# Fused pre-LayerNorm graph-attention layer: hand-synchronised five-engine pipeline over 32 batches, with fp16 hi/lo split matmuls and a factored leaky-ReLU softmax

A Trainium2 kernel in raw Bass, reviewed for correctness before it was run.

## The reference

~~~python
import numpy as np
import jax
import jax.numpy as jnp
def _softmax(x, axis=-1):
    return jax.nn.softmax(x, axis=axis)
def _gelu(x):
    return jax.nn.gelu(x, approximate=True)
def _silu(x):
    return jax.nn.silu(x)
def _sigmoid(x):
    return jax.nn.sigmoid(x)
def _layernorm(x, axis=-1, eps=1e-5):
    m = jnp.mean(x, axis=axis, keepdims=True)
    v = jnp.var(x, axis=axis, keepdims=True)
    return (x - m) / jnp.sqrt(v + eps)
def _scatter_add(tgt, idx, src, axis=0):
    return tgt.at[idx].add(src)
def _segment_sum(src, seg, n):
    return jax.ops.segment_sum(src, seg, n)
kernel_name = 'mk_adj_preln_d1_adj_1024_ce7db2'
def setup_inputs(seed: int = 0):
    np.random.seed(seed)
    _w = jnp.asarray
    def _rec_inputs():
        import jax
        import jax.numpy as jnp
        _gk = jax.random.key(seed)
        x = -0.0003929 + 0.9999 * jax.random.normal(jax.random.fold_in(_gk, 1), (32, 512, 1024), jnp.float32)
        _w = (1.0 + jnp.arange(512, dtype=jnp.float32)) ** -0.5
        _w = _w / _w.mean()
        _pij = jnp.clip(0.0078125 * _w[:, None] * _w[None, :], 0.0, 1.0)
        _a = jax.random.uniform(jax.random.fold_in(_gk, 2), (512, 512)) < _pij
        _a = jnp.logical_or(_a, jnp.swapaxes(_a, -1, -2))
        _a = jnp.logical_or(_a, jnp.eye(512, dtype=bool))
        _af = _a.astype(jnp.float32)
        _af = _af * jax.random.uniform(jax.random.fold_in(_gk, 3), (512, 512), jnp.float32, 0.05, 0.198159)
        adj = _af
        return x, adj
    x, adj = _rec_inputs()
    def _L0_gnn_setup():
        import jax, jax.numpy as jnp
        import numpy as np
        NEG_SLOPE = 0.01
        key = jax.random.key(seed)
        k1, k2, k3, k4, k5 = jax.random.split(key, 5)
        B, C, N, O = (32, 512, 1024, 512)
        x = jax.random.normal(k1, (B, C, N), dtype=jnp.float32)
        wq = jax.random.normal(k2, (C,), dtype=jnp.float32) * (1.0 / np.sqrt(C))
        wk = jax.random.normal(k3, (C,), dtype=jnp.float32) * (1.0 / np.sqrt(C))
        wm = jax.random.normal(k4, (O, C), dtype=jnp.float32) * (1.0 / np.sqrt(C))
        bm = jax.random.normal(k5, (O,), dtype=jnp.float32) * 0.01
        return {'x': x, 'wq': wq, 'wk': wk, 'wm': wm, 'bm': bm}
    _L0_gnn_all = _L0_gnn_setup()
    _L0_gnn_in = {k: v for k, v in _L0_gnn_all.items() if k in ('wq', 'wk', 'bm', )}
    del _L0_gnn_all
    return {
        "x": x,
        "adj": adj,
        "L0_gnn_wq": _L0_gnn_in["wq"],
        "L0_gnn_wk": _L0_gnn_in["wk"],
        "L0_gnn_bm": _L0_gnn_in["bm"],
    }
def reference(x, adj, L0_gnn_wq, L0_gnn_wk, L0_gnn_bm):
    import jax
    import jax.numpy as jnp
    def _L0_gnn_ref(x, wq, wk, wm, bm):
        import jax, jax.numpy as jnp
        import numpy as np
        NEG_SLOPE = 0.01
        q = jnp.einsum('c,bcn->bn', wq, x)
        k = jnp.einsum('c,bcn->bn', wk, x)
        scores = q[:, None, :] + k[:, :, None]
        scores = jnp.where(scores > 0, scores, NEG_SLOPE * scores)
        att = jax.nn.softmax(scores, axis=-1)
        agg = jnp.einsum('bcn,bmn->bcm', x, att)
        out = jnp.einsum('oc,bcm->bom', wm, agg) + bm[None, :, None]
        return jax.nn.relu(out)
    h = jnp.maximum(_layernorm(x, axis=-1), 0.0)
    x = x + _L0_gnn_ref(h, L0_gnn_wq, L0_gnn_wk, adj, L0_gnn_bm)
    return x
_drawn_inputs = setup_inputs
def setup_inputs(seed=0):
    import zlib
    import numpy as np
    out = dict(_drawn_inputs(seed))
    spreads = {}
    factors = {'L0_gnn_wq': 8.0, 'L0_gnn_wk': 8.0, 'L0_gnn_bm': 6.631}
    for name, (base, spread) in spreads.items():
        noise = np.random.default_rng([zlib.crc32(name.encode()), seed]).standard_normal(out[name].shape)
        drawn = base * np.exp(spread * noise) if base else spread * noise
        out[name] = jnp.asarray(drawn.astype(out[name].dtype))
    for name, factor in factors.items():
        out[name] = (out[name] * factor).astype(out[name].dtype)
    return out
~~~

## The kernel

A first version; none has passed the check yet.

The kernel normalises each batch, forms q and k, and builds the softmax numerator as the maximum of two rank-one products of exponentials, so only four short columns per tile pass through Exp. It applies the weight before aggregation, carries fp16 high and low parts of h, v and p for near-fp32 accuracy, and divides by the denominator after the second matmul. Each engine runs its own program with counting semaphores. The next batch's normalisation, projections and numerators overlap the current batch's eight output units, and a loop over batch pairs keeps buffer parity static.

~~~python
from contextlib import ExitStack
import concourse.bass as bass
from concourse import mybir
F32 = mybir.dt.float32
F16 = mybir.dt.float16
I32 = mybir.dt.int32
ALU = mybir.AluOpType
ACT = mybir.ActivationFunctionType
AX = mybir.AxisListType
P = 128
H_SCALE = 2.0 ** 10
P_SCALE = 2.0 ** 15
V_BITS = 2.0 ** 9
Q_BITS = 2.0 ** 12
EPS = 1e-5
LEAK = 0.01
NEWTON = 3
def gnn_layer(nc, x, adj, wq, wk, bm, out):
    B, C, N = x.shape
    O = adj.shape[0]
    CT, NT, OT = C // P, N // P, O // P
    HALF = N // 2
    MT = HALF // P
    U = 2 * OT
    G = 2 * NT
    assert C == O == 512 and HALF == 512 and B % 2 == 0
    PAIRS = B // 2 - 1
    with ExitStack() as ctx:
        def sb(name, shape, dt=F32):
            return ctx.enter_context(nc.sbuf_tensor(name, shape, dt))
        def bank(name):
            return ctx.enter_context(nc.psum_tensor(name, [P, 512], F32))
        def sem(name):
            return ctx.enter_context(nc.semaphore(name))
        xs = sb("xs", [P, 2, CT, N])
        h_hi = sb("h_hi", [P, 2, CT, N], F16)
        h_lo = sb("h_lo", [P, 2, CT, N], F16)
        h32 = sb("h32", [P, 2, N])
        v_hi = sb("v_hi", [P, NT, O], F16)
        v_lo = sb("v_lo", [P, NT, O], F16)
        p_hi = sb("p_hi", [P, 2, NT, HALF], F16)
        p_lo = sb("p_lo", [P, 2, NT, HALF], F16)
        p32 = sb("p32", [P, 4, HALF])
        leak32 = sb("leak32", [P, 4, HALF])
        psum_n = sb("psum_n", [P, 2, HALF])
        rden = sb("rden", [P, 2, HALF])
        z = sb("z", [P, 2, HALF])
        res = sb("res", [P, U, HALF])
        wmT_hi = sb("wmT_hi", [P, CT, O], F16)
        wmT_lo = sb("wmT_lo", [P, CT, O], F16)
        wqk = sb("wqk", [P, CT, 4], F16)
        ident = sb("ident", [P, P])
        ones = sb("ones", [P, 1])
        bias_o = sb("bias_o", [P, OT])
        unscale_o = sb("unscale_o", [P, OT])
        unscale_q = sb("unscale_q", [P, 2])
        wm_nat = xs[:, 1, :, 0:C]
        wqk_row = res[:, 0:2, :]
        scrap = res[:, 2:8, :]
        wqk_col = sb("wqk_col", [P, 2, CT])
        rows = sb("rows", [P, OT + 2])
        pow2 = sb("pow2", [P, OT + 2])
        inv2 = sb("inv2", [P, OT + 2])
        stats = sb("stats", [P, CT, 2, 6])
        moments = sb("moments", [P, CT, 2])
        var_eps = sb("var_eps", [P, CT])
        rstd = sb("rstd", [P, CT])
        half_y2 = sb("half_y2", [P, CT])
        t_y = sb("t_y", [P, CT])
        ln_scale = sb("ln_scale", [P, 2, CT])
        ln_shift = sb("ln_shift", [P, 2, CT])
        qk4 = sb("qk4", [P, NT, 4])
        qk = sb("qk", [P, 2, NT])
        qs = sb("qs", [P, 2, NT])
        qmax_p = sb("qmax_p", [P, 1])
        qmax = sb("qmax", [P, 1])
        zcol = sb("zcol", [P, NT])
        earg = sb("earg", [P, 4, NT])
        ecol = sb("ecol", [P, 4, NT])
        AB = sb("AB", [P, 2, NT])
        rcol = sb("rcol", [P, 2, MT])
        acc = [bank("acc0"), bank("acc1")]
        vps = [bank("vps0"), bank("vps1")]
        a_ps, b_ps, r_ps = bank("a_ps"), bank("b_ps"), bank("r_ps")
        small = bank("small")
        qk_ps = small[:, 0:4 * NT].rearrange("p (t j) -> p t j", j=4)
        den_ps = small[:, 64:64 + 2 * MT].rearrange("p (h t) -> p h t", h=2)
        qmax_ps = small[:, 128:256]
        s_w = sem("weights_loaded")
        s_wx = sem("x1_may_load")
        s_x = [[sem(f"x_loaded_{j}_{c}") for c in range(CT)] for j in range(2)]
        s_id = sem("constants_ready")
        s_abs = sem("abs_sums")
        s_su = sem("setup_vector")
        s_wt = sem("wmT_transposed")
        s_wh = sem("wmT_hi_ready")
        s_wl = sem("wmT_lo_ready")
        s_ln = sem("ln_chain")
        s_h32 = sem("h32_ready")
        s_hlo = sem("h_split")
        s_qk = sem("qk_done")
        s_qc = sem("q_chain")
        s_qmT = sem("qmax_spread")
        s_exp = sem("exponentials")
        s_bc = sem("ab_spread")
        s_lk = sem("leak_ready")
        s_p = sem("numerator_ready")
        s_phi = sem("p_hi_ready")
        s_plo = sem("p_lo_ready")
        s_sum = sem("numerator_summed")
        s_den = sem("denominator")
        s_rc = sem("reciprocal")
        s_rT = sem("reciprocal_spread")
        s_rd = sem("rden_ready")
        s_v = sem("v_psum_done")
        s_vhi = sem("v_hi_ready")
        s_vlo = [sem(f"v_split_{i}") for i in range(2)]
        s_acc = sem("unit_accumulated")
        s_z = [sem(f"z_ready_{i}") for i in range(2)]
        s_y = [sem(f"relu_done_{i}") for i in range(2)]
        s_add = sem("unit_finished")
        s_st = [sem(f"stored_{k}") for k in range(U)]
        def nxt(b, by=1):
            j = b[1] + by
            return (b[0] + j // 2, j % 2)
        def cnt(b, per, n):
            return b[0] * (2 * per) + (b[1] * per + n)
        first = (0, 0)
        def is_first(b):
            return isinstance(b[0], int) and b == first
        LN_OPS = 3 + 3 * NEWTON + 2 + 1
        Q_OPS = 12
        block = ctx.enter_context(nc.Block())
        @block.sync
        def _(sp):
            def load_x(b, c, bb=None):
                src = x[bb if bb is not None else b[0] * 2 + b[1], c * P:(c + 1) * P, :]
                sp.dma_start(xs[:, b[1], c, :], src).then_inc(s_x[b[1]][c], 16)
            def store(b, k):
                hf, ot = divmod(k, OT)
                sp.wait_ge(s_add, cnt(b, U, k + 1))
                dst = out[b[0] * 2 + b[1], ot * P:(ot + 1) * P, hf * HALF:(hf + 1) * HALF]
                sp.dma_start(dst, res[:, k, :]).then_inc(s_st[k], 16)
            for c in range(CT):
                load_x(first, c)
            sp.dma_start(wm_nat, adj.rearrange("(t p) c -> p t c", p=P)).then_inc(s_w, 16)
            for i, w in enumerate((wq, wk)):
                sp.dma_start(wqk_row[:, i, :], w.partition_broadcast(P)).then_inc(s_w, 16)
                with nc.allow_non_contiguous_dma(reason="512 weights, once"):
                    sp.dma_start(wqk_col[:, i, :], w.rearrange("(t p) -> p t", p=P)).then_inc(s_w, 16)
            with nc.allow_non_contiguous_dma(reason="512 biases, once"):
                sp.dma_start(bias_o[:, :], bm.rearrange("(t p) -> p t", p=P)).then_inc(s_w, 16)
            sp.wait_ge(s_wx, 1)
            for c in range(CT):
                load_x((0, 1), c)
            def period(b, load):
                for k in range(U):
                    store(b, k)
                    if load and k >= OT:
                        load_x(nxt(b, 2), k - OT)
            with sp.Fori(0, PAIRS) as i:
                period((i, 0), True)
                period((i, 1), True)
            period((PAIRS, 0), False)
            period((PAIRS, 1), False)
            for k in range(U):
                sp.wait_ge(s_st[k], 16 * B)
        @block.tensor
        def _(pe):
            def transposed_weights():
                pe.wait_ge(s_id, 3)
                pe.wait_ge(s_su, 7)
                for ct in range(CT):
                    if ct >= 2:
                        pe.wait_ge(s_wl, ct)
                    for ot in range(OT):
                        mm = pe.transpose(vps[ct % 2][:, ot * P:(ot + 1) * P],
                                          wm_nat[:, ot, ct * P:(ct + 1) * P], ident[:, :])
                    mm.then_inc(s_wt, 1)
                pe.wait_ge(s_wl, CT + 1)
            def project_qk(b):
                pe.wait_ge(s_hlo, cnt(b, CT, CT))
                for nt in range(NT):
                    for ct in range(CT):
                        for part, hp in enumerate((h_hi, h_lo)):
                            mm = pe.matmul(qk_ps[:, nt, :], hp[:, b[1], ct, nt * P:(nt + 1) * P], wqk[:, ct, :],
                                           start=(ct == 0 and part == 0), stop=(ct == CT - 1 and part == 1))
                mm.then_inc(s_qk, 1)
            def spread_qmax(b):
                pe.wait_ge(s_qc, cnt(b, Q_OPS, 5))
                pe.transpose(qmax_ps, qmax_p[:, 0:1].to_broadcast([P, P]), ident[:, :]).then_inc(s_qmT, 1)
            def spread_ab(b, hf):
                pe.wait_ge(s_exp, cnt(b, 1, 1))
                pe.wait_ge(s_p, cnt(b, G, NT * hf))
                for which, dst in ((2, a_ps), (3, b_ps)):
                    for t in range(MT):
                        mt = hf * MT + t
                        mm = pe.transpose(dst[:, t * P:(t + 1) * P],
                                          ecol[:, which, mt:mt + 1].to_broadcast([P, P]), ident[:, :])
                mm.then_inc(s_bc, 1)
            def v_tile(b, nt):
                pe.wait_ge(s_vlo[nt % 2], cnt(b, NT // 2, nt // 2))
                ps, cols = vps[nt % 2], slice(nt * P, (nt + 1) * P)
                for ct in range(CT):
                    hi, lo = h_hi[:, b[1], ct, cols], h_lo[:, b[1], ct, cols]
                    pe.matmul(ps[:, :], hi, wmT_hi[:, ct, :], start=(ct == 0), stop=False)
                    pe.matmul(ps[:, :], hi, wmT_lo[:, ct, :], start=False, stop=False)
                    mm = pe.matmul(ps[:, :], lo, wmT_hi[:, ct, :], start=False, stop=(ct == CT - 1))
                mm.then_inc(s_v, 1)
            def unit(b, k):
                hf, ot = divmod(k, OT)
                if ot == 0:
                    pe.wait_ge(s_plo, cnt(b, G, NT * (hf + 1)))
                pe.wait_ge(s_z[k % 2], cnt(b, U // 2, k // 2))
                ps, cols = acc[k % 2], slice(ot * P, (ot + 1) * P)
                for nt in range(NT):
                    if k == 0:
                        pe.wait_ge(s_vlo[nt % 2], cnt(b, NT // 2, nt // 2 + 1))
                    pe.matmul(ps[:, :], v_hi[:, nt, cols], p_hi[:, hf, nt, :], start=(nt == 0), stop=False)
                    pe.matmul(ps[:, :], v_hi[:, nt, cols], p_lo[:, hf, nt, :], start=False, stop=False)
                    mm = pe.matmul(ps[:, :], v_lo[:, nt, cols], p_hi[:, hf, nt, :],
                                   start=False, stop=(nt == NT - 1))
                mm.then_inc(s_acc, 1)
            def denominator(b, hf):
                pe.wait_ge(s_sum, cnt(b, G - 2, (NT - 1) * (hf + 1)))
                for t in range(MT):
                    mm = pe.matmul(den_ps[:, hf, t:t + 1], psum_n[:, hf, t * P:(t + 1) * P], ones[:, :],
                                   start=True, stop=True)
                mm.then_inc(s_den, 1)
            def spread_reciprocal(b, hf):
                pe.wait_ge(s_rc, cnt(b, 2, hf + 1))
                for t in range(MT):
                    mm = pe.transpose(r_ps[:, t * P:(t + 1) * P],
                                      rcol[:, hf, t:t + 1].to_broadcast([P, P]), ident[:, :])
                mm.then_inc(s_rT, 1)
            def v_tiles(b):
                for nt in range(NT - 2):
                    v_tile(b, nt)
                spread_ab(b, 1)
                for nt in range(NT - 2, NT):
                    v_tile(b, nt)
            def period(b, more):
                denominator(b, 0)
                unit(b, 0)
                spread_reciprocal(b, 0)
                for k in range(1, OT):
                    unit(b, k)
                denominator(b, 1)
                unit(b, OT)
                spread_reciprocal(b, 1)
                if more:
                    project_qk(nxt(b))
                unit(b, OT + 1)
                if more:
                    spread_qmax(nxt(b))
                unit(b, OT + 2)
                if more:
                    spread_ab(nxt(b), 0)
                unit(b, OT + 3)
                if more:
                    v_tiles(nxt(b))
            transposed_weights()
            project_qk(first)
            spread_qmax(first)
            spread_ab(first, 0)
            v_tiles(first)
            with pe.Fori(0, PAIRS) as i:
                period((i, 0), True)
                period((i, 1), True)
            period((PAIRS, 0), True)
            period((PAIRS, 1), False)
        @block.scalar
        def _(act):
            def setup():
                act.wait_ge(s_w, 16 * 6)
                for ot in range(OT):
                    act.activation(scrap[:, ot, :], wm_nat[:, ot, :], ACT.Abs, accum_out=rows[:, ot:ot + 1]).then_inc(s_abs, 1)
                for i in range(2):
                    act.activation(scrap[:, OT + i, :], wqk_row[:, i, :], ACT.Abs,
                                   accum_out=rows[:, OT + i:OT + i + 1]).then_inc(s_abs, 1)
                for ct in range(CT):
                    act.wait_ge(s_wt, ct + 1)
                    act.activation(wmT_hi[:, ct, :], vps[ct % 2][:, :], ACT.Copy).then_inc(s_wh, 1)
            def normalise(b, ct):
                if ct == 0:
                    act.wait_ge(s_ln, cnt(b, LN_OPS, LN_OPS))
                    if not is_first(b):
                        act.wait_ge(s_v, cnt(b, NT, -NT))
                if not is_first(b) or ct >= 2:
                    act.wait_ge(s_hlo, cnt(b, CT, ct - 1))
                sc, sh = ln_scale[:, b[1], ct:ct + 1], ln_shift[:, b[1], ct:ct + 1]
                act.activation(h_hi[:, b[1], ct, :], xs[:, b[1], ct, :], ACT.Relu, bias=sh, scale=sc)
                act.activation(h32[:, ct % 2, :], xs[:, b[1], ct, :], ACT.Relu, bias=sh,
                               scale=sc).then_inc(s_h32, 1)
            def exponentials(b):
                act.wait_ge(s_qc, cnt(b, Q_OPS, 11))
                act.activation(ecol[:, :, :], earg[:, :, :], ACT.Exp).then_inc(s_exp, 1)
            def leak(b, t):
                hf, nt = divmod(t, NT)
                if nt == 0:
                    act.wait_ge(s_bc, cnt(b, 2, hf + 1))
                    act.wait_ge(s_qc, cnt(b, Q_OPS, 12))
                if not is_first(b) or t >= 4:
                    act.wait_ge(s_p, cnt(b, G, t - 3))
                act.activation(leak32[:, t % 4, :], b_ps[:, :], ACT.Copy,
                               scale=AB[:, 1, nt:nt + 1]).then_inc(s_lk, 1)
            def p_upper(b, t):
                hf, nt = divmod(t, NT)
                act.wait_ge(s_p, cnt(b, G, t + 1))
                if nt == 0 and not is_first(b):
                    act.wait_ge(s_acc, cnt(b, U, OT * (hf + 1) - U))
                act.activation(p_hi[:, hf, nt, :], p32[:, t % 4, :], ACT.Copy).then_inc(s_phi, 1)
            def v_upper(b, nt):
                act.wait_ge(s_v, cnt(b, NT, nt + 1))
                act.activation(v_hi[:, nt, :], vps[nt % 2][:, :], ACT.Copy,
                               scale=1.0 / H_SCALE).then_inc(s_vhi, 1)
            def relu(b, k):
                hf, ot = divmod(k, OT)
                act.wait_ge(s_z[k % 2], cnt(b, U // 2, k // 2 + 1))
                act.wait_ge(s_st[k], cnt(b, 16, 0))
                act.activation(res[:, k, :], z[:, k % 2, :], ACT.Relu, bias=bias_o[:, ot:ot + 1],
                               scale=unscale_o[:, ot:ot + 1]).then_inc(s_y[k % 2], 1)
            def copy_reciprocal(b, hf):
                act.wait_ge(s_rT, cnt(b, 2, hf + 1))
                act.activation(rden[:, hf, :], r_ps[:, :], ACT.Copy).then_inc(s_rd, 1)
            def numerator_pair(b, t, between=()):
                leak(b, t)
                leak(b, t + 1)
                for f in between:
                    f()
                p_upper(b, t)
                p_upper(b, t + 1)
            def v_slots(b, before):
                for m in range(NT // 2):
                    if m == 0:
                        before()
                    v_upper(b, 2 * m)
                    numerator_pair(b, 2 * m + 2, [lambda m=m: v_upper(b, 2 * m + 1)])
            def period(b, more):
                numerator_pair(b, NT + 2)
                copy_reciprocal(b, 0)
                relu(b, 0)
                numerator_pair(b, NT + 4)
                relu(b, 1)
                numerator_pair(b, NT + 6)
                if more:
                    normalise(nxt(b), 0)
                    normalise(nxt(b), 1)
                relu(b, 2)
                if more:
                    normalise(nxt(b), 2)
                    normalise(nxt(b), 3)
                relu(b, 3)
                copy_reciprocal(b, 1)
                relu(b, 4)
                if more:
                    exponentials(nxt(b))
                relu(b, 5)
                if more:
                    numerator_pair(nxt(b), 0)
                relu(b, 6)
                if more:
                    v_slots(nxt(b), lambda: relu(b, 7))
                else:
                    relu(b, 7)
            setup()
            for ct in range(CT):
                normalise(first, ct)
            exponentials(first)
            numerator_pair(first, 0)
            v_slots(first, lambda: None)
            with act.Fori(0, PAIRS) as i:
                period((i, 0), True)
                period((i, 1), True)
            period((PAIRS, 0), True)
            period((PAIRS, 1), False)
        @block.vector
        def _(dve):
            def setup():
                n = [0]
                def link(ins):
                    n[0] += 1
                    ins.then_inc(s_su, 1)
                    dve.wait_ge(s_su, n[0])
                dve.memset(ones[:, :], 1.0).then_inc(s_id, 1)
                dve.wait_ge(s_abs, OT + 2)
                link(dve.tensor_scalar(rows[:, :], rows[:, :], 1e-25, 1e30, ALU.max, ALU.min))
                link(dve.tensor_scalar(pow2[:, :].bitcast(I32), rows[:, :].bitcast(I32), 0x7F800000, None,
                                       ALU.bitwise_and))
                link(dve.reciprocal(inv2[:, :], pow2[:, :]))
                for ot in range(OT):
                    ins = dve.tensor_scalar(wm_nat[:, ot, :], wm_nat[:, ot, :], inv2[:, ot:ot + 1], V_BITS,
                                            ALU.mult, ALU.mult)
                    ins.then_inc(s_su, 1)
                n[0] += OT
                for i in range(2):
                    ins = dve.tensor_scalar(wqk_col[:, i, :], wqk_col[:, i, :], inv2[:, OT + i:OT + i + 1], Q_BITS,
                                            ALU.mult, ALU.mult)
                    ins.then_inc(s_su, 1)
                dve.tensor_scalar(unscale_o[:, :], pow2[:, 0:OT], 1.0 / V_BITS, None, ALU.mult).then_inc(s_su, 1)
                dve.tensor_scalar(unscale_q[:, :], pow2[:, OT:OT + 2], 1.0 / (Q_BITS * H_SCALE), None,
                                  ALU.mult).then_inc(s_su, 1)
                n[0] += 4
                dve.wait_ge(s_su, n[0])
                hi = wqk[:, :, :].rearrange("p t (i s) -> p s i t", s=2)
                link(dve.tensor_copy(hi[:, 0], wqk_col[:, :, :]))
                dve.tensor_tensor(hi[:, 1], wqk_col[:, :, :], hi[:, 0], ALU.subtract).then_inc(s_wl, 1)
                for ct in range(CT):
                    dve.wait_ge(s_wh, ct + 1)
                    dve.tensor_tensor(wmT_lo[:, ct, :], vps[ct % 2][:, :], wmT_hi[:, ct, :],
                                      ALU.subtract).then_inc(s_wl, 1)
                dve.wait_ge(s_wt, CT)
                dve.memset(t_y[:, 0:1], 0.0).then_inc(s_wx, 1)
            def statistics(b, cts):
                for ct in cts:
                    dve.wait_ge(s_x[b[1]][ct], (b[0] + 1) * 16)
                    for s in range(2):
                        ins = dve.bn_stats(stats[:, ct, s, :], xs[:, b[1], ct, s * HALF:(s + 1) * HALF])
                if cts[-1] == CT - 1:
                    ins.then_inc(s_ln, 1)
            def normaliser(b):
                n = [1]
                def link(ins):
                    ins.then_inc(s_ln, 1)
                    n[0] += 1
                    dve.wait_ge(s_ln, cnt(b, LN_OPS, n[0]))
                dve.wait_ge(s_ln, cnt(b, LN_OPS, 1))
                dve.memset(half_y2[:, :], 0.0)
                for ct in range(CT):
                    ins = dve.bn_aggr(moments[:, ct, :], stats[:, ct, :, :].rearrange("p s j -> p (s j)"))
                link(ins)
                link(dve.tensor_scalar(var_eps[:, :], moments[:, :, 1], EPS, None, ALU.add))
                link(dve.tensor_scalar(rstd[:, :].bitcast(I32), var_eps[:, :].bitcast(I32), -0.5, float(0x5F3759DF),
                                       ALU.mult, ALU.add))
                for _ in range(NEWTON):
                    link(dve.scalar_tensor_tensor(out=half_y2[:, :], in0=rstd[:, :], scalar=-0.5, in1=rstd[:, :],
                                                  op0=ALU.mult, op1=ALU.mult))
                    link(dve.tensor_tensor(t_y[:, :], half_y2[:, :], var_eps[:, :], ALU.mult))
                    link(dve.scalar_tensor_tensor(out=rstd[:, :], in0=t_y[:, :], scalar=1.5, in1=rstd[:, :],
                                                  op0=ALU.add, op1=ALU.mult))
                link(dve.tensor_scalar(ln_scale[:, b[1], :], rstd[:, :], H_SCALE, None, ALU.mult))
                dve.scalar_tensor_tensor(out=ln_shift[:, b[1], :], in0=moments[:, :, 0], scalar=-H_SCALE,
                                         in1=rstd[:, :], op0=ALU.mult, op1=ALU.mult).then_inc(s_ln, 1)
                assert n[0] + 1 == LN_OPS
            def h_lower(b, ct):
                dve.wait_ge(s_h32, cnt(b, CT, ct + 1))
                dve.tensor_tensor(h_lo[:, b[1], ct, :], h32[:, ct % 2, :], h_hi[:, b[1], ct, :],
                                  ALU.subtract).then_inc(s_hlo, 1)
            def q_link(b, n, ins):
                ins.then_inc(s_qc, 1)
                dve.wait_ge(s_qc, cnt(b, Q_OPS, n))
            def q_head(b):
                dve.wait_ge(s_qk, cnt(b, 1, 1))
                q_link(b, 1, dve.tensor_copy(qk4[:, :, :], qk_ps))
                parts = qk4[:, :, :].rearrange("p t (i s) -> p s i t", s=2)
                q_link(b, 2, dve.tensor_tensor(qs[:, :, :], parts[:, 0], parts[:, 1], ALU.add))
                for i in range(2):
                    q_link(b, 3 + i, dve.tensor_scalar(qk[:, i, :], qs[:, i, :], unscale_q[:, i:i + 1], None,
                                                       ALU.mult))
                dve.tensor_reduce(qmax_p[:, :], qk[:, 0, :], AX.X, ALU.max).then_inc(s_qc, 1)
            def q_tail(b):
                dve.wait_ge(s_qmT, cnt(b, 1, 1))
                q_link(b, 6, dve.tensor_reduce(qmax[:, :], qmax_ps, AX.X, ALU.max))
                dve.tensor_scalar(earg[:, 0, :], qk[:, 0, :], qmax[:, 0:1], None, ALU.subtract).then_inc(s_qc, 1)
                dve.tensor_scalar(zcol[:, :], qk[:, 1, :], qmax[:, 0:1], None, ALU.add).then_inc(s_qc, 1)
                dve.wait_ge(s_qc, cnt(b, Q_OPS, 8))
                dve.tensor_scalar(earg[:, 1, :], earg[:, 0, :], LEAK, None, ALU.mult).then_inc(s_qc, 1)
                dve.tensor_scalar(earg[:, 2, :], zcol[:, :], 1.0 - LEAK, 0.0, ALU.mult, ALU.min).then_inc(s_qc, 1)
                dve.tensor_scalar(earg[:, 3, :], zcol[:, :], LEAK - 1.0, 0.0, ALU.mult, ALU.min).then_inc(s_qc, 1)
                dve.wait_ge(s_exp, cnt(b, 1, 1))
                q_link(b, 12, dve.tensor_scalar(AB[:, :, :], ecol[:, 0:2, :], P_SCALE, None, ALU.mult))
            def numerator(b, t):
                hf, nt = divmod(t, NT)
                dve.wait_ge(s_lk, cnt(b, G, t + 1))
                if not is_first(b) or t >= 4:
                    ago = t - 4
                    done = ((NT - 1) * (ago // NT) + max(ago % NT, 1)) if ago >= 0 else \
                        (NT - 1) + max(ago + NT, 1) - (G - 2)
                    dve.wait_ge(s_sum, cnt(b, G - 2, done))
                dve.scalar_tensor_tensor(out=p32[:, t % 4, :], in0=a_ps[:, :], scalar=AB[:, 0, nt:nt + 1],
                                         in1=leak32[:, t % 4, :], op0=ALU.mult, op1=ALU.max).then_inc(s_p, 1)
            def p_lower(b, t):
                hf, nt = divmod(t, NT)
                dve.wait_ge(s_phi, cnt(b, G, t + 1))
                dve.tensor_tensor(p_lo[:, hf, nt, :], p32[:, t % 4, :], p_hi[:, hf, nt, :],
                                  ALU.subtract).then_inc(s_plo, 1)
            def numerator_pair(b, t, between=()):
                numerator(b, t)
                numerator(b, t + 1)
                for f in between:
                    f()
                p_lower(b, t)
                p_lower(b, t + 1)
            def v_lower(b, nt):
                dve.wait_ge(s_vhi, cnt(b, NT, nt + 1))
                dve.scalar_tensor_tensor(out=v_lo[:, nt, :], in0=vps[nt % 2][:, :], scalar=1.0 / H_SCALE,
                                         in1=v_hi[:, nt, :], op0=ALU.mult,
                                         op1=ALU.subtract).then_inc(s_vlo[nt % 2], 1)
            def reciprocal(b, hf):
                dve.wait_ge(s_den, cnt(b, 2, hf + 1))
                dve.reciprocal(rcol[:, hf, :], den_ps[:, hf, :]).then_inc(s_rc, 1)
            def normalised(b, k):
                hf, ot = divmod(k, OT)
                if ot == 0:
                    dve.wait_ge(s_rd, cnt(b, 2, hf + 1))
                dve.wait_ge(s_acc, cnt(b, U, k + 1))
                dve.wait_ge(s_y[k % 2], cnt(b, U // 2, k // 2))
                dve.tensor_tensor(z[:, k % 2, :], acc[k % 2][:, :], rden[:, hf, :],
                                  ALU.mult).then_inc(s_z[k % 2], 1)
            def v_slots(b, before):
                for m in range(NT // 2):
                    if m == 0:
                        before()
                    v_lower(b, 2 * m)
                    numerator_pair(b, 2 * m + 2, [lambda m=m: v_lower(b, 2 * m + 1)])
            def period(b, more):
                reciprocal(b, 0)
                numerator_pair(b, NT + 2)
                if more:
                    statistics(nxt(b), [0, 1])
                normalised(b, 0)
                numerator_pair(b, NT + 4)
                if more:
                    statistics(nxt(b), [2, 3])
                    normaliser(nxt(b))
                normalised(b, 1)
                numerator_pair(b, NT + 6)
                if more:
                    h_lower(nxt(b), 0)
                normalised(b, 2)
                if more:
                    h_lower(nxt(b), 1)
                    h_lower(nxt(b), 2)
                reciprocal(b, 1)
                normalised(b, 3)
                if more:
                    h_lower(nxt(b), 3)
                normalised(b, 4)
                if more:
                    q_head(nxt(b))
                normalised(b, 5)
                if more:
                    q_tail(nxt(b))
                normalised(b, 6)
                if more:
                    numerator_pair(nxt(b), 0)
                    v_slots(nxt(b), lambda: normalised(b, 7))
                else:
                    normalised(b, 7)
            setup()
            statistics(first, [0, 1, 2, 3])
            normaliser(first)
            for ct in range(CT):
                h_lower(first, ct)
            q_head(first)
            q_tail(first)
            numerator_pair(first, 0)
            v_slots(first, lambda: None)
            with dve.Fori(0, PAIRS) as i:
                period((i, 0), True)
                period((i, 1), True)
            period((PAIRS, 0), True)
            period((PAIRS, 1), False)
        @block.gpsimd
        def _(pool):
            pool.memset(ident[:, :], 1.0).then_inc(s_id, 1)
            pool.wait_ge(s_id, 2)
            pool.affine_select(out=ident[:, :], in_=ident[:, :], compare_op=ALU.is_equal, fill=0.0, base=0,
                               pattern=[[-1, P]], channel_multiplier=1).then_inc(s_id, 1)
            def summed(b, t):
                hf, nt = divmod(t, NT)
                pool.wait_ge(s_p, cnt(b, G, t + 1))
                if nt == 1 and not is_first(b):
                    pool.wait_ge(s_den, cnt(b, 2, hf - 1))
                if nt > 1:
                    pool.wait_ge(s_sum, cnt(b, G - 2, (NT - 1) * hf + nt - 1))
                acc_in = p32[:, (t - 1) % 4, :] if nt == 1 else psum_n[:, hf, :]
                pool.tensor_tensor(psum_n[:, hf, :], acc_in, p32[:, t % 4, :], ALU.add).then_inc(s_sum, 1)
            def finish(b, k):
                hf, ot = divmod(k, OT)
                pool.wait_ge(s_y[k % 2], cnt(b, U // 2, k // 2 + 1))
                pool.tensor_tensor(res[:, k, :], res[:, k, :], xs[:, b[1], ot, hf * HALF:(hf + 1) * HALF],
                                   ALU.add).then_inc(s_add, 1)
            def period(b, more):
                summed(b, NT + 2)
                summed(b, NT + 3)
                summed(b, NT + 4)
                summed(b, NT + 5)
                finish(b, 0)
                summed(b, NT + 6)
                summed(b, NT + 7)
                for k in range(1, 6):
                    finish(b, k)
                if more:
                    summed(nxt(b), 1)
                finish(b, 6)
                if more:
                    summed(nxt(b), 2)
                    summed(nxt(b), 3)
                finish(b, 7)
                if more:
                    for t in range(4, NT):
                        summed(nxt(b), t)
                    summed(nxt(b), NT + 1)
            for t in range(1, NT):
                summed(first, t)
            summed(first, NT + 1)
            with pool.Fori(0, PAIRS) as i:
                period((i, 0), True)
                period((i, 1), True)
            period((PAIRS, 0), True)
            period((PAIRS, 1), False)
_INS = ["x", "adj", "L0_gnn_wq", "L0_gnn_wk", "L0_gnn_bm"]
def kernel(**inputs):
    import numpy as _np
    import concourse.bacc as _bacc
    from concourse import mybir as _mybir
    from concourse.bass_utils import run_bass_kernel_spmd as _run
    nc = _bacc.Bacc("TRN2", target_bir_lowering=False, num_devices=1)
    arrays, args = {}, []
    for name in _INS:
        a = _np.ascontiguousarray(inputs[name])
        arrays[f"in_{name}_dram"] = a
        args.append(nc.dram_tensor(f"in_{name}_dram", a.shape, _mybir.dt.from_np(a.dtype), kind="ExternalInput").ap())
    shape = tuple(inputs["x"].shape)
    args.append(nc.dram_tensor("out_0_dram", shape, _mybir.dt.from_np(_np.dtype("float32")), kind="ExternalOutput").ap())
    gnn_layer(nc, *args)
    r = _run(nc, [arrays], core_ids=[0])
    return r.results[0]["out_0_dram"]
~~~

## The check

The check is the build for the chip, then a run in the instruction-level simulator with its race detector on. The run must end, and the outputs must be finite and agree with the reference within bounds. The ways it can end:

A. it passes
B. a data race: two accesses to the same memory (SBUF, PSUM or DRAM) that nothing orders, a PSUM bank conflict among them
C. a semaphore race: a wait that different increments can meet, or an increment or clear that is not ordered with a wait and can change what the wait sees
D. deadlock or hang: instructions wait on each other for ever, whether the build finds the cycle, the simulator stops, or the run times out
E. NaN or inf turns up in an output or on the way
F. wrong values: finite, but they differ from the reference by more than the check allows
G. a read of memory that was never written or still holds another tile's data, or an access out of bounds
H. the build refuses the kernel: no space, an operand or instruction that the hardware rules do not allow, or a check of the builder such as low-precision accumulation
I. the chip stops the program with an error

## The review, before the run

**Space.** The large SBUF tensors total 176128 bytes per partition and the rest about 1 KiB, below the roughly 208 KiB usable. Eight full PSUM banks are declared and eight exist.

**Setup.** Six DMAs feed `s_w`, and ACT waits for `16 * 6`. `s_su` is 3 after the links and 7 after the four `wm_nat` scalings, which is PE's wait. Pool's `wait_ge(s_id, 2)` needs both memsets, since the third increment follows it. Reuse of `vps` waits on `s_wl >= ct`, and the extra `wqk` increment makes that `wmT_lo[ct-2]`. `wm_nat` lies in x slot 1, whose load waits on `s_wx`, raised after `s_wt` reaches 4.

**Bank `small`.** It holds q/k, denominators and the qmax spread, so it is the likeliest bank conflict.
- `denominator(b,1)` follows `spread_reciprocal(b,0)`, which waits on `s_rc` from DVE's read.
- `project_qk(next)` follows `spread_reciprocal(b,1)`, guarded the same way.
- `spread_qmax` waits for `s_qc` 5, after the q/k copy.
- The next `denominator` waits on `s_sum`, fed by numerators issued after `q_link(b, 6, ...)`.
- No accumulation group is open when another `start=True` hits the bank.

**Other banks.**
- `r_ps` has no direct guard. `spread_reciprocal(b,1)` waits for `reciprocal(b,1)`, which follows `normalised(b,0)` on DVE, and that waited on `s_rd`. The next batch closes the same way through `normalised(b,4)`.
- `a_ps`/`b_ps` rewrites wait for `s_p` at `NT * hf`. Numerators follow the leaks through `s_lk`.
- `acc` waits on `s_z` and `vps` on `s_vlo`. ACT and DVE reads of one `vps` bank are ordered by `s_vhi`.

**Rings of four.** Numerator t overwrites slot t-4. At t=12, `ago`=8 gives 7+1=8, which is `summed(9)`, the reader of tile 8. At t=0 of a later batch the offset is 7+4-14=-3, which is `summed(12)` of the previous batch. `p_lower` of the old slot has already waited on ACT's `p_upper`. Leak slots wait for `s_p` t-3.

**Longer reuse.** `normalise` waits for `8*(batch-1)` v tiles, so PE has finished with that h parity. `p_hi` waits for the four units of its half in the previous batch. `psum_n` waits for `s_den` at `2*batch+hf-1`. `load_x` for tile c follows `s_add` of unit c+4, after both residual reads. `relu` waits on its own `s_st[k]`, so each store semaphore has one DMA in flight.

**Counts.** LN is 1+1+2+9+1+1=15. The q chain is 12. Sums are 14 per batch. The loop covers batches 0–29 and prepares batch 30. The tail runs 30 and 31, and the last period prepares nothing. Symbolic waits evaluate nonnegative at i=0.

**Deadlock.** The tight chain is `v_tile(5)`, `spread_ab(b,1)`, `v_tile(6)`. The spread needs eight numerators. Numerators 6 and 7 are in slot m=2, ahead of `v_lower(6)` in m=3, so it advances. `normalised(7)`, `relu(7)` and `finish(7)` precede the sums that numerator 8 needs.

**Same-engine dependencies.** Dependent DVE and Pool chains wait on their own semaphore, which the Trainium skill's "VectorE: DVE Perf Modes" page gives as one cure for a read-after-write between two DVE instructions.

**Numerics.** With d=q-qmax and z=k+qmax, the factors are exp(d)·exp(min(.99z,0)) and exp(.01d)·exp(min(-.99z,0)); their maximum is the shifted leaky exponential. p stays near or below 2^15, h near 5632 and scaled v near the same, all inside fp16. The denominator is about 2^15 or more. Three Newton steps suffice for rstd. Scales cancel through `unscale_o` and `unscale_q`.

**Operands.** Each DVE instruction has at most one PSUM input, and Pool touches none. Matmul dtypes agree, and transposes are fp32 to fp32.

**Least trust.** The builder's acceptance of less common forms: stride-zero `to_broadcast` transposes, `Copy` with a pointer scale, positional `tensor_reduce(..., AX.X, ALU.max)`, and flattened `bn_aggr` input. After that, the indirect ordering on `small` and `r_ps`.

Chances: A 0.63, B 0.08, C 0.04, D 0.04, E 0.02, F 0.05, G 0.02, H 0.11, I 0.01.

Forecast: A

## The result

The version passed the check.

## Why

The pass is one run. No earlier try and no run with a part left out is shown. The reasons below come from reading the code, and every slip named is "not run".

**Bank `small`.** PE writes q/k sums, denominators and the qmax spread there; DVE reads all three.
- `spread_qmax` waits with `pe.wait_ge(s_qc, cnt(b, Q_OPS, 5))`. Step 1 is the q/k copy and step 5 the last write of `qmax_p`. With 4 in place of 5, PE could read `qmax_p` before it is written.
- `project_qk(nxt(b))` has two guards. It follows `spread_reciprocal(b, 1)` on PE. Its own `s_hlo` wait also needs `h_lower(nxt(b), 3)`, which DVE issues after `reciprocal(b, 1)`.
- `denominator(b, 1)` needs sum 14 of the batch, hence numerator 15, which DVE issues after `reciprocal(b, 0)`.

Each q/k accumulation group finishes before the next `start`, so no `start` clears the bits of an open group.

**`r_ps`.** PE has no direct wait on ACT's copy. `spread_reciprocal(b, 1)` waits for `s_rc`, raised by `reciprocal(b, 1)`. DVE issues that after `normalised(b, 0)`, which has waited on `s_rd`. Without `dve.wait_ge(s_rd, cnt(b, 2, hf + 1))`, `normalised(b, 0)` could read `rden` before ACT writes it. `r_ps` would still be held, since `normalised(b, 2)` waits for `relu(b, 0)`, which ACT issues after the copy.

**The `p32` ring.** Numerator t overwrites tile t-4.
- The term `max(ago % NT, 1)` matters because tile 0 of each half is read by `summed` of tile 1. Numerator 4 waits for sum 1, and numerator 12 for 7 + 1 = 8. Without the `max`, numerator 4 would wait for 0 and could overwrite tile 0 before Pool reads it.
- Across batches, t = 0 gives 7 + 4 - 14 = -3. That is the eleventh sum of the previous batch, the reader of tile 12.
- ACT's fp16 reader, `p_upper`, is covered because `p_lower` of the old tile waits for `s_phi` and that wait precedes the numerator on DVE.

**`spread_ab(b, 1)` among the v tiles.** PE issues tiles 0 to 5, then this spread, which waits for eight numerators, then tiles 6 and 7. ACT and DVE reach numerators 6 and 7 in slot m = 2, behind `v_upper(4)` and `v_lower(4)`. Tile 4 is already issued, so the chain moves. Had the spread stood before tile 4, PE would wait for `s_p` while ACT waited for `s_v` of tile 4: a deadlock.

**Double-buffered h.** `normalise` waits for `cnt(b, NT, -NT)`, which is 8 × (batch - 1). That covers the v tiles of the last batch with the same parity. The `h32` slots are held by `cnt(b, CT, ct - 1)`, the lower half written from the tile two steps back.

**x and stores.** The load of tile c follows the store of unit c + 4, so both residual reads are done. `relu` waits on `s_st[k]`, so each result slot has one store in flight.

**Numbers.** For z > 0 the factors give d and 0.01d - 0.99z; for z < 0 they give d + 0.99z and 0.01d. Each is one leaky-ReLU branch of the score minus the leaky row maximum, so p is at most about 2^15, and the denominator at least about that. A `P_SCALE` of 2^16 would exceed fp16's largest finite value, 65504.

The pass does not settle how near the errors come to the bounds, nor which of two overlapping guards is needed.

## On a chip

The simulator pass leaves open the chip's accuracy, and no error margin is shown. Several producers carry no increment of their own, such as the `h_hi` activation and the first three `bn_aggr` calls, so the code relies on a later instruction of the same engine completing after them. No chip run is shown.

## The review in hindsight

The forecast was right. The steps that mattered most were the ring offsets 8 and -3, the order of slot m = 2 before `v_lower(6)`, and the indirect chain through `normalised(b,0)` for `r_ps`.

There are small gaps. "the rest about 1 KiB" is loose: the remaining tensors add up to 1692 bytes, which changes nothing against 208 KiB. The review did not trace the `h32` slots, `rcol`, or the order from the write of `h_hi` to its readers, a write with no `then_inc` of its own (it did trace the reuse of the h parity); the first and last rest on ACT lines and the second on PE and DVE order.

It ranked the order on `small` second among the places of least trust. It missed that `project_qk` is also held by `s_hlo`, since `h_lower(nxt(b), 3)` follows `reciprocal(b, 1)` on DVE. The doubt put on builder acceptance could not be closed from the code; the pass closes it for this build.

## What to carry to other kernels

In a hand-synchronised pipeline, when a buffer has no direct wait between its last reader and its next writer, follow the program order of a third engine until a wait closes the chain, and do it again across the batch boundary. Evaluate each wait formula at the ends of the ring and at the first trip, because a tile consumed together with its neighbour shifts the count by one. Where one engine alternates between feeding and waiting, list the other engines' order around that wait and check that nothing it needs stands behind something it has yet to issue. For a PSUM bank shared by several results, check order by bank, as the Trainium skill's "PSUM — Partial Sum Buffer" page advises, and not by column.
